# A change to a kernel

A Trainium2 kernel in raw Bass. Each change is traced through the code before it is run; then its result is given, and at the end why.

## The inputs

From the reference program:

~~~python
kernel_name = 'mk_prb_d1_jaxref_r2_d10c29'
_drawn_inputs = setup_inputs
def setup_inputs(seed: int=0):
    np.random.seed(seed)
    _w = jnp.asarray
    def _L0_attn_setup():
        import jax, jax.numpy as jnp
        import numpy as np
        B, S, D, H = (4, 1024, 512, 16)
        HD = D // H
        key = jax.random.key(seed)
        ks = jax.random.split(key, 5)
        s = 1.0 / np.sqrt(D)
        return {'x': jax.random.normal(ks[0], (B, S, D), dtype=jnp.float32), 'W_attn': jax.random.normal(ks[1], (D, 3 * D), dtype=jnp.float32) * s, 'b_attn': jnp.zeros((3 * D,), dtype=jnp.float32), 'W_proj': jax.random.normal(ks[2], (D, D), dtype=jnp.float32) * s, 'b_proj': jnp.zeros((D,), dtype=jnp.float32)}
    _L0_attn_in = _L0_attn_setup()
    def _L0_ffn_setup():
        import jax, jax.numpy as jnp
        import numpy as np
        BLOCK = 16
        _GRID = jnp.array([0.0, 0.5, 1.0, 1.5, 2.0, 3.0, 4.0, 6.0], dtype=jnp.float32)
        _MID = jnp.array([0.25, 0.75, 1.25, 1.75, 2.5, 3.5, 5.0], dtype=jnp.float32)
        def fp4_quant_dequant(x):
            shape = x.shape
            xb = x.reshape(shape[:-1] + (shape[-1] // BLOCK, BLOCK))
            scale = jnp.max(jnp.abs(xb), axis=-1, keepdims=True) / 6.0
            scale = jnp.maximum(scale, jnp.float32(1e-12))
            xn = xb / scale
            idx = jnp.searchsorted(_MID, jnp.abs(xn))
            q = _GRID[idx] * jnp.sign(xn) * scale
            return q.reshape(shape)
        def fp4_linear(x, w):
            xq = fp4_quant_dequant(x)
            wq = fp4_quant_dequant(w)
            return jnp.einsum('bsk,nk->bsn', xq, wq)
        key = jax.random.key(seed)
        k1, k2, k3, k4 = jax.random.split(key, 4)
        H, I = (512, 1408)
        x = jax.random.normal(k1, (4, 2048, H), dtype=jnp.float32)
        w_gate = jax.random.normal(k2, (I, H), dtype=jnp.float32) * 0.02
        w_up = jax.random.normal(k3, (I, H), dtype=jnp.float32) * 0.02
        w_down = jax.random.normal(k4, (H, I), dtype=jnp.float32) * 0.02
        return {'x': x, 'w_gate': w_gate, 'w_up': w_up, 'w_down': w_down}
    _L0_ffn_in = _L0_ffn_setup()
    _d = {'L0_attn_x': _L0_attn_in['x'], 'L0_attn_W_attn': _L0_attn_in['W_attn'], 'L0_attn_b_attn': _L0_attn_in['b_attn'], 'L0_attn_W_proj': _L0_attn_in['W_proj'], 'L0_attn_b_proj': _L0_attn_in['b_proj'], 'L0_ffn_w_gate': _L0_ffn_in['w_gate'], 'L0_ffn_w_up': _L0_ffn_in['w_up'], 'L0_ffn_w_down': _L0_ffn_in['w_down']}
    _x0 = _d['L0_attn_x']
    _d['L0_attn_x'] = jax.random.normal(jax.random.fold_in(jax.random.key(seed), 1), (8, 1024, 512), dtype=_x0.dtype)
    del _x0
    return _d
def setup_inputs(seed=0):
    import zlib
    import numpy as np
    out = dict(_drawn_inputs(seed))
    spreads = {'L0_attn_b_attn': (0.0, 0.1), 'L0_attn_b_proj': (0.0, 0.1)}
    factors = {}
    for name, (base, spread) in spreads.items():
        noise = np.random.default_rng([zlib.crc32(name.encode()), seed]).standard_normal(out[name].shape)
        drawn = base * np.exp(spread * noise) if base else spread * noise
        out[name] = jnp.asarray(drawn.astype(out[name].dtype))
    for name, factor in factors.items():
        out[name] = (out[name] * factor).astype(out[name].dtype)
    return out
~~~

## The kernel

This version passes the check below. Parts that the changes do not touch are left out, as marked.

~~~python
from contextlib import ExitStack
import concourse.bass as bass
from concourse import mybir
P = 128
ALU = mybir.AluOpType
ACT = mybir.ActivationFunctionType
AX = mybir.AxisListType
F32 = mybir.dt.float32
F32R = mybir.dt.float32r
BF16 = mybir.dt.bfloat16
HEADS = 16
EPS = 1e-5
MASKED = -1e30
BLK = 16
# ... lines 15 to 20 left out
    def after(self, name, shape, dt=F32):
# ... lines 22 to 31 left out
def attention(nc, ctx, banks, memory, shared, x, w_attn, b_attn, w_proj, b_proj, w_gate, w_up, w_down, qk_scratch, ones_scratch,
              inv_scratch, acc, wq):
    B, S, D = x.shape
    HD = D // HEADS
    KC = D // P
    ST = S // P
# ... lines 38 to 40 left out
    HP = 2 * HD
# ... lines 42 to 54 left out
    ST_RING, SLOTS, XR = 3, 4, 4
# ... lines 56 to 102 left out
    assert NQ == 2 and XR == PER and AHEAD == ST - XR and len(QK) == NQK and len(PROJ) == NQK + ST + ST - XR
    assert ND % 2 == 0
    F = w_gate.shape[0]
    FC = F // P
# ... lines 107 to 111 left out
    assert UNITS == B * PER_BATCH + 1 and D == KC * P and PER_BATCH == 4 and len(LEFT) == PER_BATCH + 1
    NB = D // BLK
    sb = memory.after
    def sem(name):
        return ctx.enter_context(nc.semaphore(name))
    norm_stats = sb("norm_stats", [P, B * ST, 2])
    wa = sb("wa", [P, 2, KC, 3 * D], F32R)
    stack01 = sb("stack01", [P, 2, 4, S], F32R)
    arena = sb("arena", [P, 2, KC, S], F32R)
    stage = sb("stage", [P, 2, 2, QC])
    v = sb("v", [P, ST, D])
# ... lines 123 to 125 left out
    xs = sb("xs", [P, XR, D])
    yt = sb("yt", [P, G, S])
    wp = sb("wp", [P, KC, D])
    bqk = sb("bqk", [P, 2 * G])
    bvc = sb("bvc", [P, KC])
    bp = sb("bp", [P, D])
# ... lines 132 to 135 left out
    rob = sb("rob", [P, 4, D])
# ... lines 137 to 142 left out
    shared.xsc = sb("xsc", [P, 3, D // BLK])
    ps_s = banks.enter_context(nc.psum_tensor("ps_s", [P, S], F32))
    ps_st = banks.enter_context(nc.psum_tensor("ps_st", [P, ST_RING, 512], F32))
# ... lines 146 to 149 left out
    w_load = [sem(f"a_w_load{i}") for i in range(KC)]
# ... lines 151 to 154 left out
    x_in = [sem(f"a_x_in{i}") for i in range(XR)]
# ... lines 156 to 162 left out
    t_full = sem("a_t_full")
    t_hi, t_lo = sem("a_t_hi"), sem("a_t_lo")
# ... lines 165 to 197 left out
    ONE = 1
    LOOPED = [*x_in, bn_part, bn_tile, var_eps, rstd, normed, kept, d_full, t_full, t_hi, t_lo, qk_hi, qk_lo, *qk_out,
# ... lines 200 to 206 left out
    def w_stage(k):
        return pt[:, k * 3 * D:(k + 1) * 3 * D]
    def stack(p):
        s = p % SLOTS
        return stack01[:, s] if s < 2 else arena[:, s - 2]
# ... lines 212 to 216 left out
    def v_head(t, p, h):
        first = (2 * p + h) * HD
        return v[:, t, first:first + HD]
# ... lines 220 to 223 left out
    def both_sums(p):
        if p in X_SUMS:
            return xs[:, :, :].rearrange("p (h a) n -> p h (a n)", h=2)
# ... lines 227 to 229 left out
    def exps(kt):
        cols = (ST - kt) * P
        a = pt[:, PT0[kt]:PT0[kt] + 2 * cols] if kt < RINGED else tail[:, TAIL0[kt]:TAIL0[kt] + 2 * cols]
        return a.rearrange("p (h n) -> p h n", h=2)
    def parity_tiles(kt, s):
        return kt + (s - kt) % 2
    def exps_of_parity(kt, h, s):
        return by_tile(exps(kt)[:, h])[:, parity_tiles(kt, s) - kt::2]
    def y_rows(h, s):
        first = (h + 2 * s) * HD
        return slice(first, first + HD)
    def y_cols(kt, s):
        return slice(parity_tiles(kt, s) // 2 * P, QC)
    def scores_bank(p, n):
        if n % 2 == 0:
            return ps_s[:, :]
        return ps_st[:, ST_RING - 1] if p == 0 or (p == 1 and n < AHEAD_OF_ALL) else ps_dense[:, 0]
    def maxima_bank(p):
        return ps_s[:, 0:P] if p == 0 else ps_dense[:, 0, 0:P]
    def y_bank(p):
        return ps_dense[:, 1] if p % 2 == 0 else ps_y[:, :]
    def den_bank(p):
        return ps_dense[:, 0] if p < PAIRS - 1 else ps_s[:, 0:QC]
    NDEN = PAIRS - 1
    unit_space = [pt[:, i * 5 * D:(i + 1) * 5 * D].rearrange("p (a n) -> p a n", a=5) for i in range(2)]
    unit_scales = [pt[:, 10 * D + i * 3 * NB:10 * D + (i + 1) * 3 * NB].rearrange("p (a n) -> p a n", a=3) for i in range(2)]
    LINKS = 5
    def turn(b, i):
        return b * PER_BATCH + i
    def unit_of(b, rest, i):
        if rest is None:
            return LEFT[i]
        matrix, first = rest
        return [(GATE, b), (DOWN, b), (UP, b), (matrix, b + first)][i]
    def weights(matrix, u):
        if matrix == DOWN:
            return w_down.rearrange("(r p) f -> p r f", p=P)[:, :, bass.ds(u * P, P)]
        return [w_gate, w_up][matrix][bass.ds(u * P, P), :]
    def slot_turns(b, i):
        return b * (PER_BATCH // 2) + i // 2
    DOWN_READY = FC - 2
    PIECES_AT = [(), (), (0,), (1,), (2,), (3, 4), (5,), (6, 7)]
    def beside_projection(final):
# ... lines 273 to 280 stand in the diff
    for i, at in enumerate([("QK", 14, 1), ("QK", 15, 1), ("V", 6, 1)]):
        BESIDE[at] = [(1, 2 * i), (1, 2 * i + 1)]
    assert len(TWOS) * 2 == TILES and AHEAD_OF_ALL >= EARLY + FLAT[:FLAT.index("S0")].count("T")
    NEEDS = {("QK", i): (c + 1) * PER for i, (_, _, c) in enumerate(QK)}
    NEEDS.update({("V", t): t + 1 for t in range(ST)})
    def batches(eng, body):
        with eng.Fori(0, B - 1) as b:
            body(b, False)
        body(B - 1, True)
    def batches_in_line(body):
        for b in range(B):
            body(b, b == B - 1)
    def batches_and_rest_in_line(body):
        for first, end, matrix, unit in REST:
            for b in range(first, end):
                body(b, False, (matrix, unit - first))
        body(B - 1, True, None)
    def batches_and_rest(eng, body):
        for first, end, matrix, unit in REST:
            with eng.Fori(first, end) as b:
                body(b, False, (matrix, unit - first))
        body(B - 1, True, None)
    def sync(sp):
        for t in range(XR):
            sp.dma_start(xs[:, t], x[0, t * P:(t + 1) * P, :]).then_inc(x_in[t], DMA)
        for k in range(KC):
            sp.dma_start(w_stage(k), w_attn[k * P:(k + 1) * P, :]).then_inc(w_load[k], DMA)
        rows = w_proj.rearrange("(k p) n -> p k n", p=P)
        sp.dma_start(wp[:, :, :], rows).then_inc(p_load, DMA)
        for s in LOOPED:
            sp.sem_inc(s, ONE)
        sp.dma_start(bqk[:, :], b_attn[0:2 * D].rearrange("(g p) -> p g", p=P),
                     allow_slow_non_contiguous=True).then_inc(b_load, DMA)
        sp.dma_start(bp[:, :], b_proj.unsqueeze(0).to_broadcast([P, D])).then_inc(b_load, DMA)
        sp.wait_ge(consts, 1)
        sp.dma_start(ones_scratch.rearrange("o (t n) -> (o t) n", n=HD), ones[0:2 * S // HD, :]).then_inc(ones_out, DMA)
        sp.wait_ge(ones_out, DMA)
        sp.wait_ge(w_lo, KC - 1)
        sp.wait_ge(w_lo_pool, 1)
        def load_x(b, t):
            sp.wait_ge(t_hi, ONE + b * ST + max(t - XR + 1, 0))
            sp.dma_start(xs[:, t % XR], x[b, t * P:(t + 1) * P, :]).then_inc(x_in[t % XR], DMA)
        def body(b, final, rest):
            for t in range(XR, ST):
# ... lines 325 to 403 left out
            for p in range(PAIRS):
# ... lines 405 to 414 left out
                if p == PAIRS - 3:
# ... lines 416 to 418 left out
                    else:
                        for t in range(XR):
# ... lines 421 to 435 left out
    def gpsimd(pool):
# ... lines 437 to 450 left out
        def inv_std(b, t, n=1):
            pool.wait_ge(bn_tile, ONE + b * ST + t + n)
            var = mv[:, t:t + n, 1]
            nc.gpsimd.tensor_tensor(var, var, eps[:, :].to_broadcast([P, n]), ALU.add).then_inc(var_eps, n)
            pool.wait_ge(var_eps, ONE + b * ST + t + n)
            nc.gpsimd.tensor_tensor(var, var, mhalf[:, :].to_broadcast([P, n]), ALU.pow).then_inc(rstd, n)
        inv_std(0, 0, XR)
# ... lines 458 to 460 left out
        def body(b, final):
            for t in range(XR, ST):
                inv_std(b, t)
            def x_and_bias(t):
                pool.wait_ge(res_in[t % 2], ONE + b * (ST // 2) * DMA + (t // 2 + 1) * DMA)
                nc.gpsimd.tensor_tensor(res[:, t % 2], res[:, t % 2], bp[:, :], ALU.add).then_inc(o_res, 1)
            def sum_up(p, kt):
                pool.wait_ge(st_exp, ONE + b * PAIRS * NPARTS + p * NPARTS + PART0[kt + 1])
                if kt > 1:
                    pool.wait_ge(summed_up, ONE + b * SUMS + SUMS0[p] + kt - 1)
                both = both_sums(p)
                cols = slice(kt * P, S)
                if kt == 1:
                    nc.gpsimd.tensor_tensor(both[:, :, cols], exps(0)[:, :, cols], exps(1), ALU.add).then_inc(summed_up, 1)
                else:
                    nc.gpsimd.tensor_tensor(both[:, :, cols], both[:, :, cols], exps(kt), ALU.add).then_inc(summed_up, 1)
            for i in range(2):
                pool.wait_ge(qk_out[i], ONE + b * (NQK // 2) * DMA + (NQK // 2) * DMA)
            for p in range(PAIRS):
                if p == PAIRS - 1 and not final:
                    inv_std(b + 1, 0, XR)
                if SUMMED_IN[p] is not None:
                    pool.wait_ge(den_full, ONE + b * PAIRS + SUMMED_IN[p] + 1)
                for kt in SUM_ORDER[:summed(p) - 1]:
                    sum_up(p, kt)
            pool.wait_ge(bias_sum, 1)
            for t in range(ST):
                x_and_bias(t)
        batches(pool, body)
    def vector(dve):
        def stats(b, t):
            dve.wait_ge(x_in[t % XR], ONE + b * (ST // XR) * DMA + (t // XR + 1) * DMA)
            nc.vector.bn_stats(st6[:, t % 2], xs[:, t % XR]).then_inc(bn_part, 1)
            if t == 0:
                dve.wait_ge(kept, ONE + b)
            dve.wait_ge(bn_part, ONE + b * ST + t + 1)
            nc.vector.memset(carrier[:, :], 0.0)
            nc.vector.bn_aggr(mv[:, t], st6[:, t % 2]).then_inc(bn_tile, 1)
        def norm(b, t):
# ... lines 500 to 509 stand in the diff
            nc.vector.tensor_tensor(wa[:, 1, k], w_stage(k), wa[:, 0, k].bitcast(F32), ALU.subtract).then_inc(w_lo, 1)
        for t in range(XR):
            stats(0, t)
        for t in range(XR):
            norm(0, t)
        for k in range(POOL_W):
            low_of_w(k)
        dve.wait_ge(bv_load, DMA)
        dve.wait_ge(consts, 2)
        for k in range(KC):
            nc.vector.tensor_scalar(yt[:, k, 0:P], ident[:, :], 0.0, bvc[:, k:k + 1], ALU.mult, ALU.add).then_inc(bias_cols, 1)
# ... lines 521 to 527 stand in the diff
        def body(b, final):
            def row_max(p, n):
                h, q = TILE[n]
                dve.wait_ge(s_full, ONE + b * PAIRS * TILES + p * TILES + n + 1)
                nc.vector.tensor_reduce(mx[:, h * ST + q:h * ST + q + 1], scores_bank(p, n)[:, 0:(q + 1) * P], axis=AX.X,
                                        op=ALU.max, negate=True).then_inc(s_max, 1)
            def split_max(p):
                dve.wait_ge(m_full, ONE + b * PAIRS + p + 1)
                dve.wait_ge(m_in, ONE + b * PAIRS * 2 * DMA + p * 2 * DMA)
                nc.vector.tensor_copy(mr[:, 0], maxima_bank(p)[0:TILES, :]).then_inc(m_hi, 1)
                dve.wait_ge(m_hi, ONE + b * PAIRS + p + 1)
                nc.vector.tensor_tensor(mr[:, 1], maxima_bank(p)[0:TILES, :], mr[:, 0].bitcast(F32),
                                        ALU.subtract).then_inc(m_lo, 1)
            def copy_den(p):
                if p == 0:
                    dve.wait_ge(o_out[0], ONE + b * (ST // 2) * DMA)
                else:
                    dve.wait_ge(y_div, ONE + b * PAIRS * 2 + p * 2)
                dve.wait_ge(den_full, ONE + b * PAIRS + p + 1)
                nc.vector.tensor_copy(dn, den_bank(p)).then_inc(den_copy, 1)
            def invert(p):
                dve.wait_ge(den_in, ONE + b * NDEN * 4 * DMA + (p + 1) * 4 * DMA)
                nc.vector.reciprocal(inv[:, :], den[:, :]).then_inc(inverted, 1)
            def invert_last():
                dve.wait_ge(y_div, ONE + b * PAIRS * 2 + (PAIRS - 1) * 2)
                dve.wait_ge(den_full, ONE + b * PAIRS + PAIRS)
                nc.vector.reciprocal(dn, den_bank(PAIRS - 1)).then_inc(last_inverted, 1)
            def divide(p, halves=(0, 1)):
                dve.wait_ge(pv_done, ONE + b * PAIRS * ST + (p + 1) * ST)
                if p < PAIRS - 1:
                    dve.wait_ge(inv_in, ONE + b * NDEN * 4 * DMA + (p + 1) * 4 * DMA)
                else:
                    dve.wait_ge(last_inverted, ONE + b + 1)
                first = p % 2 * HP
                for s in halves:
                    rows = slice(s * HP, (s + 1) * HP)
                    nc.vector.tensor_tensor(by_tile(yt[first:first + HP, p // 2])[:, s::2], by_tile(y_bank(p)[rows]),
                                            by_tile(ob[rows, 0]), ALU.mult).then_inc(y_div, 1)
            def add(k):
                if k >= 2:
                    dve.wait_ge(o_out[k % 2], ONE + b * (ST // 2) * DMA + (k // 2) * DMA)
                elif k == 0:
                    dve.wait_ge(y_div, ONE + b * PAIRS * 2 + PAIRS * 2)
                dve.wait_ge(o_res, ONE + b * ST + k + 1)
                filled(dve, b, "P", k)
                nc.vector.tensor_tensor(ob[:, k % 2], bank("P", k), res[:, k % 2], ALU.add).then_inc(o_sum, 1)
            def low_of_qk(i):
                g, r, c = QK[i]
                dve.wait_ge(qk_hi, ONE + b * NQK + i + 1)
                nc.vector.scalar_tensor_tensor(out=stage[:, i % 2, 1].bitcast(F32R), in0=bank("QK", i),
                                               scalar=bqk[:, r * G + g:r * G + g + 1],
                                               in1=stage[:, i % 2, 0], op0=ALU.add,
# ... lines 580 to 599 left out
            def round_unit(i):
# ... lines 601 to 603 left out
                link(n, 5, nc.vector.scalar_tensor_tensor(out=d, in0=a, scalar=1.5 * ROUND, in1=t, op0=ALU.max, op1=ALU.add))
# ... lines 605 to 620 left out
            for use in PROJ:
# ... lines 622 to 631 left out
                {"T": lambda t: low_of_x(b, t), "QK": low_of_qk, "V": v_of}[kind](i)
# ... lines 633 to 656 left out
            for p in range(PAIRS):
                for step in VECTOR_STEPS.split():
# ... lines 659 to 665 left out
                    elif step == "INV":
                        if p:
                            invert(p - 1)
                        if p == PAIRS - 1 and not final:
                            for t in range(XR):
                                norm(b + 1, t)
                        if p == PAIRS - 1 and final:
                            shared.quantise_first(dve)
                    elif step == "MAX":
                        if p + 1 < PAIRS:
                            split_max(p + 1)
                        if p == PAIRS - 2 and not final:
                            for t in range(XR):
                                stats(b + 1, t)
                    elif p > 1:
                        divide(p - 2, [int(step[1])])
            divide(PAIRS - 2)
            invert_last()
            divide(PAIRS - 1)
            if not final:
                for t in range(XR):
                    low_of_x(b + 1, t)
            else:
                shared.low_of_first(dve)
            one, two = beside_projection(final)
            for k in range(ST):
                add(k)
                if k == 0:
                    scale_unit(one)
                if k == 1:
                    round_unit(one)
                if k == 2:
                    scale_unit(two)
                if k == 3:
                    round_unit(two)
                if k == 4:
                    low_of_unit(one)
                if k == 6:
                    low_of_unit(two)
        batches_in_line(body)
    def scalar(act):
        act.dma_start(bvc[:, :], b_attn[2 * D:3 * D].rearrange("(g p) -> p g", p=P),
                      allow_slow_non_contiguous=True).then_inc(bv_load, DMA)
# ... lines 709 to 720 stand in the diff
                n = turn(b, i)
                act.wait_ge(q_t, ONE + n + 1)
                nc.scalar.activation(unit_space[i % 2][:, 2], unit_space[i % 2][:, 1], ACT.Abs, scale=ROUND).then_inc(q_abs, 1)
            def high_of_unit(i):
                n = turn(b, i)
                act.wait_ge(q_out[i % 2], ONE + slot_turns(b, i) * 2 * DMA)
                act.wait_ge(q_full, ONE + n + 1)
                nc.scalar.activation(unit_space[i % 2][:, 3].bitcast(F32R), ps_y[:, :], ACT.Copy).then_inc(q_hi, 1)
            def store_unit(i):
                matrix, u = unit_of(b, rest, i)
                act.wait_ge(q_lo, ONE + turn(b, i) + 1)
                for half in range(2):
                    act.dma_start(wq[half, :, matrix * FC + u], unit_space[i % 2][:, 3 + half]).then_inc(q_out[i % 2], DMA)
            for kind, i in PROJ:
                if (kind, i) == ("QK", 4):
                    magnitudes(0)
                if (kind, i) == ("QK", 6):
                    magnitudes(1)
                    high_of_unit(0)
                    high_of_unit(1)
                if (kind, i) == ("QK", 8) and final:
                    magnitudes(2)
                if (kind, i) == ("QK", 10) and final:
                    high_of_unit(2)
                if kind == "T":
                    high_of_x(b, i)
                if kind != "QK":
                    continue
                g, r, _ = QK[i]
                act.wait_ge(qk_out[i % 2], ONE + b * (NQK // 2) * DMA + (i // 2) * DMA)
                filled(act, b, "QK", i)
                nc.scalar.activation(stage[:, i % 2, 0].bitcast(F32R), bank("QK", i), ACT.Identity,
                                     bias=bqk[:, r * G + g:r * G + g + 1]).then_inc(qk_hi, 1)
            def load(k):
                t = OUT[k]
                act.wait_ge(o_sum, ONE + b * ST + max(k - 1, 0))
                act.dma_start(res[:, k % 2], x[b, t * P:(t + 1) * P, :]).then_inc(res_in[k % 2], DMA)
# ... lines 758 to 762 left out
            for p in range(PAIRS):
                for kt in range(ST):
# ... lines 765 to 771 left out
                    if kt == RINGED:
# ... lines 773 to 780 left out
                        nc.scalar.activation(both_sums(p)[:, :, 0:P], exps(0)[:, :, 0:P], ACT.Copy).then_inc(first_sums, 1)
                    for i, (heads, q, n) in enumerate(PARTS[kt]):
                        w = p * NPARTS + PART0[kt] + i
                        act.wait_ge(st_full, ONE + b * PAIRS * NPARTS + w + 1)
                        if len(heads) == 1:
                            nc.scalar.activation(exps(kt)[:, heads[0], q - kt * P:q - kt * P + n], ps_st[:, w % ST_RING, 0:n],
                                                 ACT.Exp, scale=SCALE).then_inc(st_exp, 1)
                        else:
                            nc.scalar.activation(exps(kt), ps_st[:, w % ST_RING, 0:2 * n].rearrange("p (h n) -> p h n", h=2),
                                                 ACT.Exp, scale=SCALE).then_inc(st_exp, 1)
                    if final and kt == 0:
                        for piece in PIECES_AT[p]:
                            shared.load_gate_up(act, piece)
            if final:
                shared.abs_first(act)
            act.wait_ge(den_full, ONE + b * PAIRS + PAIRS)
            for k in range(2):
                load(k)
            if not final:
                for t in range(XR):
                    high_of_x(b + 1, t)
            else:
                shared.high_of_first(act)
            one, two = beside_projection(final)
            for k, t in enumerate(OUT):
                act.wait_ge(o_sum, ONE + b * ST + k + 1)
                act.dma_start(acc[b, t * P:(t + 1) * P, :], ob[:, k % 2]).then_inc(o_out[k % 2], DMA)
                if k + 2 < ST:
                    load(k + 2)
                if k == 0:
                    magnitudes(one)
                if k == 2:
                    magnitudes(two)
                if k == 3:
                    high_of_unit(one)
                if k == 5:
                    high_of_unit(two)
                if k == 6:
                    store_unit(one)
            store_unit(two)
# ... lines 821 to 835 stand in the diff
            last = nc.tensor.matmul(ps_y[:, :], yt[:, k, 0:P], wp[:, k, :], start=k == 0, stop=k == KC - 1)
        last.then_inc(bias_full, 1)
        pe.wait_ge(w_lo, KC - 1)
        pe.wait_ge(w_lo_pool, 1)
        def body(b, final):
            def emptied(kind, i):
                n = DN[kind, i] - 2
                if n < 0:
                    if b:
                        pe.wait_ge(o_sum, ONE + (b - 1) * ST + ST + n + 1)
                    return
                k, j = DENSE[n]
                s, per = {"QK": (qk_lo, NQK), "V": (v_done, ST), "P": (o_sum, ST)}[k]
                pe.wait_ge(s, ONE + b * per + j + 1)
            def beside(use, third):
                tiles = BESIDE.get((*use, third), ())
                if tiles == "MAX":
                    maxima(0)
                    return
                for tile in tiles:
                    scores(*tile)
                for tile in tiles:
                    mask_scores(*tile)
            def split_product(use, left, right):
                terms = [(k, lh, rh) for k in range(KC) for lh, rh in ((0, 0), (0, 1), (1, 0))]
                for n, (k, lh, rh) in enumerate(terms):
                    if n in (len(terms) // 3, 2 * len(terms) // 3):
                        beside(use, n * 3 // len(terms) - 1)
                    last = nc.tensor.matmul(bank(*use), left(lh, k), right(rh, k), start=n == 0, stop=n == len(terms) - 1)
                last.then_inc(d_full, 1)
                beside(use, 2)
            def scores(p, n):
                h, q = TILE[n]
                keys = (q + 1) * P
                out = scores_bank(p, n)
                if n == 0:
                    pe.wait_ge(stack_in[p % SLOTS], ONE + b * (PAIRS // SLOTS) * LOADS * DMA
                               + (p // SLOTS + 1) * LOADS * DMA)
# ... lines 874 to 892 left out
            def transpose_unit(i):
# ... lines 894 to 896 left out
                for k in range(KC):
# ... lines 898 to 900 left out
            def transposed_scores(p, kt, i):
# ... lines 902 to 905 left out
                if w == ST_RING - 1:
                    pe.wait_ge(s_max, ONE + b * PAIRS * TILES + TILES + AHEAD_OF_ALL)
                pe.wait_ge(st_exp, ONE + b * PAIRS * NPARTS + max(w - ST_RING + 1, 0))
                diagonal = q == kt * P
                for j, h in enumerate(heads):
                    last = nc.tensor.matmul(ps_st[:, w % ST_RING, j * n:(j + 1) * n], stack(p)[0:KM, 2 + h, kt * P:(kt + 1) * P],
# ... lines 912 to 914 left out
            def mask_transposed(p, kt, i):
                heads, _, n = PARTS[kt][i]
                w = p * NPARTS + PART0[kt] + i
                if len(heads) == 1:
                    nc.tensor.matmul(ps_st[:, w % ST_RING, 0:P], causal[:, :], identb[:, :], start=False,
                                     stop=True).then_inc(st_full, 1)
                else:
                    nc.tensor.matmul(ps_st[:, w % ST_RING, 0:2 * n].rearrange("p (h n) -> p h n", h=2)[:, :, 0:P], causal[:, :],
# ... lines 923 to 954 left out
            for use in PROJ:
# ... lines 956 to 960 left out
                if NEEDS[use] > split:
                    split = NEEDS[use]
                    pe.wait_ge(t_lo, ONE + b * ST + split)
                if kind == "QK":
                    g, r, c = QK[i]
                    split_product(use, lambda l, k: wa[:, l, k, r * D + g * P:r * D + (g + 1) * P],
                                  lambda l, k: arena[:, l, k, c * QC:(c + 1) * QC])
                else:
                    split_product(use, lambda l, k: arena[:, l, k, i * P:(i + 1) * P],
                                  lambda l, k: wa[:, l, k, 2 * D:3 * D])
# ... lines 971 to 1008 left out
            if not final:
                for t in range(XR - 1):
# ... lines 1011 to 1016 left out
                    last = nc.tensor.matmul(bank("P", k), yt[:, g, t * P:(t + 1) * P], wp[:, g, :],
                                            start=g == 0, stop=g == G - 1)
# ... lines 1019 to 1025 left out
            if not final:
                transpose_x(b + 1, XR - 1)
# ... lines 1028 to 1048 left out
    def x_read(eng):
        eng.wait_ge(t_lo, ONE + B * ST)
# ... lines 1051 to 1054 left out
def feed_forward(nc, ctx, memory, shared, x, F, acc, wq, out):
    N, D = x.shape
    KC, FC = D // P, F // P
    NT = N // P
    CH = [(f, min(512, F - f)) for f in range(0, F, 512)]
    TR = [(f, min(8, FC - f)) for f in range(0, FC, 8)]
    assert len(CH) == 3 and len(TR) == 2
    X_AT = FC * 3 * 2 // 3
    DMA = 16
    def sem(name):
        return ctx.enter_context(nc.semaphore(name))
    over = memory.over
    wgu = over("wgu", [P, 2, 2 * FC, D], F32R, "wa")
    wd = over("wd", [P, 2, FC, D], F32R, "arena", 2 * 2 * FC * D * 4 - 2 * KC * 3 * D * 4 - 2 * 4 * 2 * D * 4)
    xqt = over("xqt", [P, 2, KC, P], F32R, "v", 3 * D * 2 * 4)
    xt = over("xt", [P, D], F32, "xs")
    xq = over("xq", [P, D], F32, "xs", D * 4)
    xa = over("xa", [P, D], F32, "xs", 2 * D * 4)
    xd = over("xd", [P, D], F32, "xs", 3 * D * 4)
# ... lines 1074 to 1079 left out
    at = over("at", [P, D], F32, "yt", 2 * FC * P * 4)
    ot = over("ot", [P, D], F32, "yt", 2 * FC * P * 4 + D * 4)
# ... lines 1082 to 1085 left out
    ps_o = ctx.enter_context(nc.psum_tensor("f_ps_o", [P, D], F32))
# ... lines 1087 to 1092 left out
    h_t, h_abs, h_q = sem("f_h_t"), sem("f_h_abs"), sem("f_h_q")
# ... lines 1094 to 1105 left out
    def quantise(chain, base, src, t, d, a, sc, scaled, absed, abs_value, done, free=lambda: None,
# ... lines 1107 to 1120 left out
        link(nc.vector.scalar_tensor_tensor(out=d, in0=a, scalar=1.5 * ROUND, in1=t, op0=ALU.max, op1=ALU.add))
# ... lines 1122 to 1128 left out
    PIECES = [(0, 0, 5), (0, 5, 5), (0, 10, 5), (0, 15, 7), (1, 0, 2), (1, 2, 8), (1, 10, 8), (1, 18, 4)]
    DOWN_LOADS = 2 * (FC - 2) + 2
    assert 2 * FC == 22 and FC == 11
    def load_gate_up(act, p):
        half, first, units = PIECES[p]
        act.dma_start(wgu[:, half, first:first + units].bitcast(F32),
                      wq[half, :, first:first + units]).then_inc(shared.wgu_in, DMA)
    shared.load_gate_up = load_gate_up
    def sync(sp):
# ... lines 1138 to 1152 left out
        with sp.Fori(4, NT) as t:
# ... lines 1154 to 1157 left out
        for t in range(NT - 4, NT):
            store(t)
            if t + 1 < NT:
                load_acc(t + 1)
        sp.wait_ge(o_out, NT * DMA)
# ... lines 1163 to 1178 left out
    def low_of_x(dve, t):
        dve.wait_ge(xt_hi, t + 1)
        nc.vector.tensor_tensor(xqt[:, 1], ps[:, 2, 0].rearrange("p (k n) -> p k n", k=KC),
                                xqt[:, 0].bitcast(F32), ALU.subtract).then_inc(xt_lo, 1)
    def vector(dve):
        def quantise_h(t):
            dve.wait_ge(h_mul, t * 3 + 3)
            quantise(h_chain, t * LINKS, h[:, :], ht[:, :], hd[:, :], ha[:, :], hs, h_t, h_abs, t + 1,
                     (h_d, t + 1, h_q))
        def quantise_last_h(n, aside):
            f, k = TR[n]
            cols, of_scales = slice(f * P, (f + k) * P), slice(f * P // BLK, (f + k) * P // BLK)
            quantise(h_chain, (NT - 1 + n) * LINKS, h[:, cols], ht[:, cols], hd[:, cols], ha[:, cols], hs[:, :, of_scales],
                     h_t, h_abs, NT + n, (h_d, NT + n, h_q), aside=aside)
# ... lines 1193 to 1195 left out
            nc.vector.tensor_tensor(h[:, f:f + n], silu[:, c, 0:n], ps[:, SLOT[c], 1, 0:n],
                                    ALU.mult).then_inc(h_mul, 1)
        def low_of_h(t, n):
            f, k = TR[n]
            dve.wait_ge(ht_hi, t * 2 + n + 1)
            slot = ht_bank(n)[:, 0:k * P].rearrange("p (k n) -> p k n", k=k)
            nc.vector.tensor_tensor(hqt[:, 1, f:f + k], slot, hqt[:, 0, f:f + k].bitcast(F32),
                                    ALU.subtract).then_inc(ht_lo, 1)
        def add(t):
            dve.wait_ge(a_in, t * DMA + DMA)
            dve.wait_ge(o_full, t + 1)
            if not isinstance(t, int) or t:
                dve.wait_ge(o_out, t * DMA)
            nc.vector.tensor_tensor(ot[:, :], ps_o[:, :], at[:, :], ALU.add).then_inc(o_add, 1)
        def step(t, first=False, second=False, last=False):
            if not first:
                quantise_h(t - 1)
            else:
                quantise_x(dve, t + 1)
                shared.all_quantised(dve)
            times_up(t, 0)
            times_up(t, 1)
            if not first and not second:
                add(t - 2)
            if not first:
                low_of_h(t - 1, 0)
                low_of_h(t - 1, 1)
            if not last:
                if not first:
                    quantise_x(dve, t + 1)
                times_up(t, 2)
                low_of_x(dve, t + 1)
        step(0, first=True)
        step(1, second=True)
        with dve.Fori(2, NT - 1) as t:
            step(t)
        step(NT - 1, last=True)
# ... lines 1233 to 1240 stand in the diff
    shared.low_of_first = lambda dve: low_of_x(dve, 0)
    def abs_x(act, t):
        act.wait_ge(x_t, t + 1)
        nc.scalar.activation(xa[:, :], xq[:, :], ACT.Abs, scale=ROUND).then_inc(x_abs, 1)
    def high_of_x(act, t):
        act.wait_ge(xt_full, t + 1)
        nc.scalar.activation(xqt[:, 0], ps[:, 2, 0].rearrange("p (k n) -> p k n", k=KC), ACT.Copy).then_inc(xt_hi, 1)
    shared.abs_first = lambda act: abs_x(act, 0)
    shared.high_of_first = lambda act: high_of_x(act, 0)
    def scalar(act):
        def abs_h(t):
            act.wait_ge(h_t, t + 1)
            nc.scalar.activation(ha[:, :], ht[:, :], ACT.Abs, scale=ROUND).then_inc(h_abs, 1)
        def silu_of(t, c):
            f, n = CH[c]
            act.wait_ge(gu_full, t * 3 + c + 1)
            nc.scalar.activation(silu[:, c, 0:n], ps[:, SLOT[c], 0, 0:n], ACT.Silu).then_inc(s_done, 1)
        def high_of_h(t, n):
            f, k = TR[n]
            act.wait_ge(ht_full, t * 2 + n + 1)
            slot = ht_bank(n)[:, 0:k * P].rearrange("p (k n) -> p k n", k=k)
            nc.scalar.activation(hqt[:, 0, f:f + k], slot, ACT.Copy).then_inc(ht_hi, 1)
        def step(t, first=False, last=False):
            if not first:
                abs_h(t - 1)
            else:
                abs_x(act, t + 1)
            silu_of(t, 0)
            silu_of(t, 1)
            if not first:
                high_of_h(t - 1, 0)
                high_of_h(t - 1, 1)
            if not first and not last:
                abs_x(act, t + 1)
            silu_of(t, 2)
            if not last:
                high_of_x(act, t + 1)
        step(0, first=True)
        with act.Fori(1, NT - 1) as t:
            step(t)
        step(NT - 1, last=True)
        for n, (f, k) in enumerate(TR):
            act.wait_ge(h_t, NT + n)
            cols = slice(f * P, (f + k) * P)
            nc.scalar.activation(ha[:, cols], ht[:, cols], ACT.Abs, scale=ROUND).then_inc(h_abs, 1)
        high_of_h(NT - 1, 0)
        high_of_h(NT - 1, 1)
    def transpose_x(pe, t):
        pe.wait_ge(x_q, t + 1)
        for k in range(KC):
            last = nc.tensor.transpose(ps[:, 2, 0, k * P:(k + 1) * P], xq[:, k * P:(k + 1) * P], ident[:, :])
        last.then_inc(xt_full, 1)
    shared.transpose_first = lambda pe: transpose_x(pe, 0)
    def tensor(pe):
        def transpose_h(t, n):
            f, k = TR[n]
            for i in range(k):
                last = nc.tensor.transpose(ht_bank(n)[:, i * P:(i + 1) * P], ht[:, (f + i) * P:(f + i + 1) * P], ident[:, :])
            last.then_inc(ht_full, 1)
        def gate_up(t, c):
            f, n = CH[c]
            for gu in range(2):
                terms = [(k, a, b) for k in range(KC) for a, b in ((0, 0), (0, 1), (1, 0))]
                for i, (k, a, b) in enumerate(terms):
                    last = nc.tensor.matmul(ps[:, SLOT[c], gu, 0:n].rearrange("p (j n) -> p j n", n=P), xqt[:, a, k],
                                            wgu[:, b, gu * FC + f // P:gu * FC + (f + n) // P, k * P:(k + 1) * P],
                                            start=i == 0, stop=i == len(terms) - 1)
            last.then_inc(gu_full, 1)
# ... lines 1309 to 1314 stand in the diff
                    transpose_x(pe, t + 2)
                last = nc.tensor.matmul(ps_o[:, :], hqt[:, a, k], wd[:, b, k], start=i == 0, stop=i == len(terms) - 1)
            last.then_inc(o_full, 1)
        def step(t, first=False, second=False, last=False):
            pe.wait_ge(xt_lo, t + 1)
            if first:
                pe.wait_ge(shared.wgu_in, len(PIECES) * DMA)
            else:
                pe.wait_ge(h_mul, t * 3)
            gate_up(t, 0)
            gate_up(t, 1)
            if second:
                shared.projected(pe)
            if not first:
                pe.wait_ge(h_q, t)
                transpose_h(t - 1, 0)
                transpose_h(t - 1, 1)
            pe.wait_ge(h_mul, t * 3 + 1)
            gate_up(t, 2)
            if first:
                transpose_x(pe, t + 1)
            else:
                pe.wait_ge(ht_lo, t * 2)
                if second:
                    pe.wait_ge(shared.wd_in, DOWN_LOADS * DMA)
                else:
                    pe.wait_ge(o_add, t - 1)
                down(t - 1, next_x=not last)
        step(0, first=True)
        step(1, second=True)
# ... lines 1345 to 1353 stand in the diff
    return sync, vector, scalar, tensor
def layer(nc, x, w_attn, b_attn, w_proj, b_proj, w_gate, w_up, w_down, out):
    B, S, D = x.shape
    groups = D // P
    with ExitStack() as ctx:
        qk_scratch = nc.dram_tensor("qk_scratch", (2, 2, groups, P, S), F32).ap()
        ones_scratch = nc.dram_tensor("ones_scratch", (2, S), F32).ap()
        inv_scratch = nc.dram_tensor("inv_scratch", (2, S), F32).ap()
        acc = nc.dram_tensor("acc_scratch", (B, S, D), F32).ap()
        wq = nc.dram_tensor("wq_scratch", (2, P, 3 * (w_gate.shape[0] // P), D), F32).ap()
        flat = "b s d -> (b s) d"
        memory, shared = Memory(nc), Shared()
        with ExitStack() as banks:
            attend = attention(nc, ctx, banks, memory, shared, x, w_attn, b_attn, w_proj, b_proj, w_gate, w_up, w_down,
                               qk_scratch, ones_scratch, inv_scratch, acc, wq)
        feed = feed_forward(nc, ctx, memory, shared, x.rearrange(flat), w_gate.shape[0], acc.rearrange(flat), wq, out.rearrange(flat))
        block = ctx.enter_context(nc.Block())
        @block.sync
        def _(sp):
            attend[0](sp)
            feed[0](sp)
        @block.gpsimd
        def _(pool):
            attend[1](pool)
        @block.vector
        def _(dve):
            attend[2](dve)
            feed[1](dve)
        @block.scalar
        def _(act):
            attend[3](act)
            feed[2](act)
        @block.tensor
        def _(pe):
            attend[4](pe)
            feed[3](pe)
_INS = ["L0_attn_x", "L0_attn_W_attn", "L0_attn_b_attn", "L0_attn_W_proj", "L0_attn_b_proj",
        "L0_ffn_w_gate", "L0_ffn_w_up", "L0_ffn_w_down"]
# ... lines 1392 to 1407 left out
~~~

## The check

Each version is built for the chip and then run in the instruction-level simulator with its race detector on. The run must end, and the outputs must be finite and agree with the reference within bounds. A version can fail by a data race, a semaphore race, a deadlock, NaN or inf, wrong values, a read of memory that it has not written, or a refusal by the build. The simulator fills memory that was never written with NaN and refuses most reads of bytes that still belong to an earlier tile.

## Change 1, to the kernel above

~~~diff
--- before.py
+++ after.py
@@ -273,8 +273,8 @@
         return (3, 4) if final else (2, 3)
     def filled(eng, b, kind, i):
         eng.wait_ge(d_full, ONE + b * ND + DN[kind, i] + 1)
-    def x_bank(t):
-        return ps_st[:, t % ST_RING]
+    def x_bank(t, first=False):
+        return ps_s[:, 0:D] if first and t == XR - 1 else ps_st[:, t % ST_RING]
     TWOS = [("QK", 8, 0), ("QK", 8, 2), ("QK", 9, 1), ("QK", 10, 0), ("QK", 10, 2), ("QK", 11, 1), ("QK", 12, 0), ("QK", 12, 2)]
     BESIDE = {at: [(0, 2 * i), (0, 2 * i + 1)] for i, at in enumerate(TWOS)}
     BESIDE["QK", 13, 1] = "MAX"
@@ -500,10 +500,10 @@
             dve.wait_ge(rstd, ONE + b * ST + t + 1)
             nc.vector.tensor_scalar(xs[:, t % XR], xs[:, t % XR], mv[:, t, 0:1], mv[:, t, 1:2],
                                     ALU.subtract, ALU.mult).then_inc(normed, 1)
-        def low_of_x(b, t):
+        def low_of_x(b, t, first=False):
             dve.wait_ge(t_hi, ONE + b * ST + t + 1)
             cols = slice(t * P, (t + 1) * P)
-            nc.vector.tensor_tensor(arena[:, 1, :, cols], x_bank(t).rearrange("p (k n) -> p k n", k=KC),
+            nc.vector.tensor_tensor(arena[:, 1, :, cols], x_bank(t, first).rearrange("p (k n) -> p k n", k=KC),
                                     arena[:, 0, :, cols].bitcast(F32), ALU.subtract).then_inc(t_lo, 1)
         def low_of_w(k):
             dve.wait_ge(w_hi, k + 1)
@@ -521,7 +521,7 @@
         for k in range(POOL_W + 1, KC):
             low_of_w(k)
         for t in range(XR):
-            low_of_x(0, t)
+            low_of_x(0, t, first=True)
         dve.wait_ge(b_load, 2 * DMA)
         dve.wait_ge(bias_full, 1)
         nc.vector.tensor_tensor(bp[:, :], ps_y[:, :], bp[:, :], ALU.add).then_inc(bias_sum, 1)
@@ -709,12 +709,12 @@
         for k in range(KC):
             act.wait_ge(w_load[k], DMA)
             nc.scalar.activation(wa[:, 0, k], w_stage(k), ACT.Copy).then_inc(w_hi, 1)
-        def high_of_x(b, t):
+        def high_of_x(b, t, first=False):
             act.wait_ge(t_full, ONE + b * ST + t + 1)
             nc.scalar.activation(arena[:, 0, :, t * P:(t + 1) * P],
-                                 x_bank(t).rearrange("p (k n) -> p k n", k=KC), ACT.Copy).then_inc(t_hi, 1)
+                                 x_bank(t, first).rearrange("p (k n) -> p k n", k=KC), ACT.Copy).then_inc(t_hi, 1)
         for t in range(XR):
-            high_of_x(0, t)
+            high_of_x(0, t, first=True)
         act.wait_ge(b_load, 2 * DMA)
         def body(b, final, rest):
             def magnitudes(i):
@@ -821,15 +821,15 @@
         batches_and_rest_in_line(body)
     def tensor(pe):
         pe.wait_ge(consts, 2)
-        def transpose_x(b, t):
-            pe.wait_ge(t_lo, ONE + b * ST + max(t - ST_RING + 1, 0))
+        def transpose_x(b, t, first=False):
+            pe.wait_ge(t_lo, ONE + b * ST + (0 if first else max(t - ST_RING + 1, 0)))
             pe.wait_ge(normed, ONE + b * ST + t + 1)
             for k in range(KC):
-                last = nc.tensor.transpose(x_bank(t)[:, k * P:(k + 1) * P], xs[:, t % XR, k * P:(k + 1) * P],
+                last = nc.tensor.transpose(x_bank(t, first)[:, k * P:(k + 1) * P], xs[:, t % XR, k * P:(k + 1) * P],
                                            ident[:, :])
             last.then_inc(t_full, 1)
         for t in range(XR):
-            transpose_x(0, t)
+            transpose_x(0, t, first=True)
         pe.wait_ge(p_load, DMA)
         for k in range(KC):
             pe.wait_ge(bias_cols, k + 1)
@@ -1233,8 +1233,10 @@
         dve.wait_ge(h_mul, NT * 3 - 1)
         quantise_last_h(0, lambda: times_up(NT - 1, 2))
         dve.wait_ge(h_mul, NT * 3)
-        quantise_last_h(1, lambda: add(NT - 2))
-        low_of_h(NT - 1, 0)
+        def between():
+            add(NT - 2)
+            low_of_h(NT - 1, 0)
+        quantise_last_h(1, between)
         low_of_h(NT - 1, 1)
         add(NT - 1)
     shared.quantise_first = lambda dve: quantise_x(dve, 0)
@@ -1309,6 +1311,9 @@
         def down(t, next_x=False, last_tile=False):
             terms = [(k, a, b) for k in range(FC) for a, b in ((0, 0), (0, 1), (1, 0))]
             for i, (k, a, b) in enumerate(terms):
+                if last_tile and (k, a, b) == (TR[1][0] * 2 // 3, 0, 0):
+                    pe.wait_ge(h_q, NT + 1)
+                    transpose_h(NT - 1, 1)
                 if last_tile and (k, a, b) == (TR[1][0], 0, 0):
                     pe.wait_ge(ht_lo, NT * 2)
                 if next_x and i == X_AT:
@@ -1345,9 +1350,8 @@
         with pe.Fori(2, NT - 1) as t:
             step(t)
         step(NT - 1, last=True)
-        for n in range(2):
-            pe.wait_ge(h_q, NT + n)
-            transpose_h(NT - 1, n)
+        pe.wait_ge(h_q, NT)
+        transpose_h(NT - 1, 0)
         pe.wait_ge(ht_lo, NT * 2 - 1)
         pe.wait_ge(o_add, NT - 1)
         down(NT - 1, last_tile=True)
~~~

### Trace

1. The diff, hunk by hunk.
 - `x_bank(t, first)`: for `first and t == XR - 1` (t = 3) the transposed x tile moves from `ps_st` slot 0 to `ps_s[:, 0:D]`.
 - `low_of_x`: gains `first`; reads `x_bank(t, first)`, increments `t_lo`.
 - The vector prologue passes `first=True` for t = 0..3.
 - `high_of_x` and the scalar prologue: the same, with `t_hi`.
 - `transpose_x`: with `first`, the wait on `t_lo` becomes ONE + 0; the tensor prologue passes `first=True`.
 - Feed-forward vector tail: `low_of_h(NT - 1, 0)` moves into the `aside` of `quantise_last_h(1, ...)`, after `add(NT - 2)`.
 - `down`: for the last tile, at one k, waits `h_q` for NT + 1 and issues `transpose_h(NT - 1, 1)`.
 - Tensor tail: only `transpose_h(NT - 1, 0)` remains before `down`.

2. Shape of the new bank. D = 512 and S = 1024, so `ps_s` is [128, 1024] fp32, 4 KiB or two banks; `ps_s[:, 0:512]` is exactly its first 2 KiB bank. Each transpose writes 128 columns, and four fill the bank. The `rearrange("p (k n) -> p k n", k=KC)` gives [128, 4, 128], as the ring slot did. TensorE output, ScalarE read and VectorE read are legal in PSUM.

3. Do all three engines choose the same bank? Prologue calls on each engine pass `first=True`: t = 0, 1, 2 give slots 0, 1, 2, and t = 3 gives `ps_s`. The printed calls for b + 1 and the T lambda leave the default, so batch 1 tile 3 uses slot 0 on all sides. The choice agrees everywhere printed.

4. Is the removed wait needed? Formerly t = 3 waited for ONE + 1, the release of slot 0 by tile 0. Now t = 3 writes a bank with no earlier tenant in this kernel. The waits at t = 0, 1, 2 had threshold ONE already. `normed >= ONE + 4` still protects `xs[:, 3]`, which DVE normalises in place. Nothing else was guarded by the lost threshold: the bias matmuls that follow use `ps_y`, with their own waits on `p_load` and `bias_cols`.

5. Can `t_lo >= ONE` be met by different increments? SP adds ONE once, and DVE adds one per `low_of_x`. DVE cannot add its first before PE has finished tile 0, which followed PE's own wait at t = 0; that wait can only be met by SP. At t = 3 the condition is already established, so no competing increment decides it.

6. Later tenants of the ring. Tile 4 uses slot 1 and waits ONE + 2 (tile 1 released). Tile 5 uses slot 2 and waits ONE + 3. Tile 6 uses slot 0 and waits ONE + 4, stronger than tile 0's release at ONE + 1. No slot is rewritten early.

7. Later tenants of `ps_s`. The first are `scores_bank(p, n)` for even n and `maxima_bank(0)`. In batch 0 the earliest scores of pair 0 are `BESIDE` entry ("QK", 8, 0). Could PE write there while ACT or DVE reads tile 3? Before projections, `if NEEDS[use] > split` leads to `pe.wait_ge(t_lo, ONE + b * ST + split)`; c = 0 needs 4 and c = 1 needs 8. The start value of `split` is in omitted lines, but QK 8 also has `stack_in` at n = 0 in `scores`, whose data come from QK results made of the arena. A `t_lo` of ONE + 4 implies DVE read the bank, and DVE waited `t_hi` at ONE + 4, so ACT's read is finished too. The Trainium skill warns that two engines on one bank and quadrant raise PSUM_COLLISION; within this bank PE finishes all four transposes before `t_full` (the increment is on the last, and matmuls complete in program order), then ACT, then DVE. Closed.

8. The vector tail. `between` does `add(NT - 2)`, then `low_of_h(NT - 1, 0)`, which waits `ht_hi >= (NT-1)*2 + 1`. ACT supplies it by `high_of_h(NT - 1, 0)`, but only after both Abs steps, and the second waits `h_t >= NT + 1`. So does the aside run after chunk 1's `h_t` increment? The body of `quantise` around `aside` is left out. The printed link that consumes `a` comes after the ACT Abs, and an aside of waiting work fits between the scaling and that link; nothing printed places it before `h_t`. If it is after, ACT proceeds: Abs 1, then `high_of_h(0)`, whose `ht_full` comes from PE's transpose 0 after `h_q >= NT`, already given by `quantise_last_h(0)`.

9. PE side of the same cycle. After `transpose_h(NT - 1, 0)` PE waits `ht_lo >= NT*2 - 1`, which is the moved `low_of_h`, and `o_add >= NT - 1`, which is `add(NT - 2)`. Both sit in `between`, and neither needs `h_q` NT + 1. `add(NT - 2)` needs `o_full >= NT - 1`, from `down(NT - 2)` inside PE's `step(NT - 1)`, already issued. PE then starts `down(NT - 1)`. No wait points backwards.

10. Inside `down`. `TR` is [(0, 8), (8, 3)], so `TR[1][0] * 2 // 3` = 5. At (5, 0, 0) PE waits `h_q >= NT + 1`; DVE gives it on leaving `quantise_last_h(1)`, needing nothing of PE beyond transpose 0. Three transposes read `ht` blocks 8..10 and raise `ht_full` to NT*2. ACT `high_of_h(1)` and DVE `low_of_h(1)` follow, giving `ht_lo = NT*2`. PE waits for that at (8, 0, 0). Terms k = 5, 6, 7 run meanwhile.

11. Do overlapping accesses clash? ACT and DVE write `hqt[:, 0/1, 8:11]` while PE reads k < 8: disjoint. At k = 8 the DVE increment covers ACT's write as well. `ht_bank(1)`'s definition is left out, but `ps_o` is a separate [128, 512] fp32 tensor, one full bank, so transposes do not clear its accumulation bits; by the Trainium skill, `first_mm` clears only the bank holding its output. An older tenant of `ht_bank(1)` is guarded by the same `h_q >= NT + 1`, after `times_up(NT - 1, 2)`.

12. Could PE write `ht_bank(1)` while DVE still reads `ht_bank(0)`? PE has waited `ht_lo >= NT*2 - 1` before `down`, so that read is complete. `low_of_h` in the chain writes only `hqt`, not `h`, `ht`, `ha` or `hd`, so the quantisation links keep their data. `add(NT - 2)` reads `ps_o` before `down` overwrites it, by `o_add`.

13. Weighing. The riskiest new access is the borrowed first bank of `ps_s`, closed by the `t_lo >= ONE + 4` condition before projections and scores. The riskiest ordering is the moved `low_of_h`, which would hang only if the unseen `aside` point preceded chunk 1's `h_t`. No printed line shows that, so the version is expected to finish with unchanged arithmetic.

Verdict before the run: it passes the check (chance of passing: 86 in 100).

### Result

The version passed the check. It also gave the right result on a Trainium2 chip.

## Why change 1 passed

A near version failed with a semaphore race:

~~~text
SemaphoreRace: Activation (I-7174) waits for semaphore $124 a_t_full >= 2, which can be met by SP (I-114) (incremented it to 1), PE (I-11871) (incremented it to 2) and also by PE (I-11871) (incremented it to 2), PE (I-11876) (incremented it to 3), PE (I-11881) (incremented it to 4), PE (I-11886) (incremented it to 5): on hardware the wait may pass after either.
~~~

From that version to this one:

~~~diff
--- before.py
+++ after.py
@@ -823,6 +823,5 @@
         pe.wait_ge(consts, 2)
         def transpose_x(b, t, first=False):
-            if not first:
-                pe.wait_ge(t_lo, ONE + b * ST + max(t - ST_RING + 1, 0))
+            pe.wait_ge(t_lo, ONE + b * ST + (0 if first else max(t - ST_RING + 1, 0)))
             pe.wait_ge(normed, ONE + b * ST + t + 1)
             for k in range(KC):
@@ -1235,6 +1234,8 @@
         quantise_last_h(0, lambda: times_up(NT - 1, 2))
         dve.wait_ge(h_mul, NT * 3)
-        quantise_last_h(1, lambda: add(NT - 2))
-        low_of_h(NT - 1, 0)
+        def between():
+            add(NT - 2)
+            low_of_h(NT - 1, 0)
+        quantise_last_h(1, between)
         low_of_h(NT - 1, 1)
         add(NT - 1)
@@ -1311,4 +1312,7 @@
             terms = [(k, a, b) for k in range(FC) for a, b in ((0, 0), (0, 1), (1, 0))]
             for i, (k, a, b) in enumerate(terms):
+                if last_tile and (k, a, b) == (TR[1][0] * 2 // 3, 0, 0):
+                    pe.wait_ge(h_q, NT + 1)
+                    transpose_h(NT - 1, 1)
                 if last_tile and (k, a, b) == (TR[1][0], 0, 0):
                     pe.wait_ge(ht_lo, NT * 2)
@@ -1347,7 +1351,6 @@
             step(t)
         step(NT - 1, last=True)
-        for n in range(2):
-            pe.wait_ge(h_q, NT + n)
-            transpose_h(NT - 1, n)
+        pe.wait_ge(h_q, NT)
+        transpose_h(NT - 1, 0)
         pe.wait_ge(ht_lo, NT * 2 - 1)
         pe.wait_ge(o_add, NT - 1)
~~~

The easiest break was in `transpose_x`. Tile 3 now has its own bank, so in the prologue no ring slot has to be released. The wait on `t_lo` looks needless there, and the near version drops it with `if not first:`.

That wait also does a second job. SP runs `for s in LOOPED: sp.sem_inc(s, ONE)`, and the list order is `normed, kept, d_full, t_full, t_hi, t_lo`. Seeing `t_lo >= ONE` therefore means SP has already seeded `t_full`. In the prologue `t_lo` can only reach ONE through SP, because DVE's first increment of it depends on PE's first tile.

The wait that remains, on `normed`, is seeded before `t_full`, so it does not order the `t_full` seed.

Without the `t_lo` wait, ACT's wait `t_full >= 2` (ONE + 1) could be met by SP (I-114) plus one PE increment, or by PE increments (I-11871, I-11876 and so on) before the seed. The message says exactly this. This version keeps `pe.wait_ge(t_lo, ONE + b * ST + (0 if first else ...))`, at ONE for all four tiles.

The rule comes from the message: a wait must not be reachable with an increment that it did not count, unless that increment is ordered after the wait or after the increments that the wait counted. Whether the near version would harm a chip run: not run.

The trace in hindsight. Step 5 came nearest to the deciding line: it showed that PE's first wait can only be met by SP's seed. It asked this of `t_lo` alone, though; that the same wait orders SP's seed of `t_full` ahead of PE's increments was never stated, and step 13 named other risks.

Step 10 is false in "needing nothing of PE beyond transpose 0": `between` runs `add(NT - 2)`, which waits `o_full >= NT - 1` from PE's `down(NT - 2)`, as step 9 itself says.

Step 8 rested on the left-out body of `quantise`, and step 11 on the left-out `ht_bank`. The clean simulator run, with its race detector on, and the right chip result settle the doubt about a hang; the simulator reported no race on `ht_bank`.

To carry over. When a wait is weakened because its buffer has moved, check which semaphore seeds it also orders: here the increments SP makes earlier in the `LOOPED` loop, such as that of `t_full`.
